# A change to a kernel

A Trainium2 kernel in raw Bass. Each change is traced through the code before it is run; then its result is given, and at the end why.

## The inputs

The reference program's inputs, by name, type and shape:

~~~text
L0_attn_x: float32 [16, 512, 128]
L0_attn_Wq: float32 [128, 128]
L0_attn_bq: float32 [128]
L0_attn_Wk: float32 [128, 128]
L0_attn_bk: float32 [128]
L0_attn_Wv: float32 [128, 128]
L0_attn_bv: float32 [128]
L0_attn_Wo: float32 [128, 128]
L0_attn_bo: float32 [128]
L0_attn_relative_k: float32 [255, 8]
L0_attn_relative_v: float32 [255, 8]
L0_ffn_router_w: float32 [128, 8]
L0_ffn_router_b: float32 [8]
L0_ffn_w1: float32 [8, 128, 256]
L0_ffn_b1: float32 [8, 256]
L0_ffn_w2: float32 [8, 256, 128]
L0_ffn_b2: float32 [8, 128]
L0_ffn_sw1: float32 [2, 128, 256]
L0_ffn_sb1: float32 [2, 256]
L0_ffn_sw2: float32 [2, 256, 128]
L0_ffn_sb2: float32 [2, 128]
~~~

## The kernel

This version passes the check below. Parts that the changes do not touch are left out, as marked.

~~~python
import math
from contextlib import ExitStack
import numpy as np
import concourse.bass as bass
from concourse import mybir
F32 = mybir.dt.float32
F16 = mybir.dt.float16
U32 = mybir.dt.uint32
U8 = mybir.dt.uint8
ALU = mybir.AluOpType
ACT = mybir.ActivationFunctionType
AX_X = mybir.AxisListType.X
P = 128
B, L, D = 16, 512, 128
H, DK = 16, 8
MAX_LEN = 128
NE, NS, HID = 8, 2, 256
EXPERTS = NS + NE
LN_EPS = 1e-5
SCALE = float(np.float32(1.0) / np.sqrt(DK).astype(np.float32))
PAIRS = B // 2
TOK = 2 * L
QT = 4
QUADS = 8
ROWS = QT * QUADS
STEPS = L // ROWS
RT = L // P
TILES = STEPS * QUADS
REL_K = 3 * QT * DK
RK_COLS = 2 * L - QT
RV_COLS = (L - ROWS) + L
NT = B * L // P
TPB = L // P
DUOS = QUADS // 2
ROUNDS = 2
# ... lines 36 to 40 left out
GROUP_STEPS = P // ROWS
FAR = 2
FAR_COLS = (RT - FAR) * P
KEYS = L + FAR_COLS
START = 1
W_SCALE = 64.0
# ... lines 47 to 50 left out
IDENT = 36
CONSTS = IDENT + P
# ... lines 53 to 58 stand in the diff
def up_bank(e, k):
    return (2 if e % 2 == 0 else 4) + k
# ... lines 61 to 64 left out
def attention_ffn(nc, x, w_qkv, cols, rows, wo_t, bo, rk_win, rv_win, rw, rb, w1, w2, b2,
                  sw1, sw2, sb2, b1_cols, consts, rel_scratch, out):
    with ExitStack() as ctx:
        def sb(name, shape, dt=F32):
            return ctx.enter_context(nc.sbuf_tensor(name, shape, dt))
        def sem(name):
            return ctx.enter_context(nc.semaphore(name))
        ps = ctx.enter_context(nc.psum_tensor("ps", [P, 8, 512], F32))
        x_pair = sb("x_pair", [P, 8, D])
        x_batch = x_pair[:, 0:TPB, :]
        attn_t = sb("attn_t", [P, B * L])
# ... lines 76 to 81 left out
        wq_s, wk_s, wv_s = (w_qkv_s[:, i, :] for i in range(3))
        wo_s = sb("wo_s", [P, D])
        cols_s, rows_s = sb("cols_s", [P, 3]), sb("rows_s", [P, 3, D])
        bq_col, bk_col, rk_last_col = (cols_s[:, i:i + 1] for i in range(3))
        bq_row, bv_row, rv_last_row = (rows_s[:, i, :] for i in range(3))
        bks_col, bk_far_col = sb("bks_col", [P, 1]), sb("bk_far_col", [P, 1])
        bo_row = sb("bo_row", [P, D])
        rk_split = sb("rk_split", [REL_K, RK_COLS], F16)
        rw_s = sb("rw_s", [P, NE])
        rw_split = sb("rw_split", [P, 2, NE], F16)
        rb_row = sb("rb_row", [P, NE])
        w1_h, w1_l = (sb(n, [P, EXPERTS, HID], F16) for n in ("w1_h", "w1_l"))
        w2_h, w2_l = (sb(n, [P, EXPERTS, 2, D], F16) for n in ("w2_h", "w2_l"))
        b1_s = sb("b1_s", [P, EXPERTS, 2])
        b2_s = sb("b2_s", [EXPERTS, D])
# ... lines 97 to 100 left out
        mv = sb("mv", [P, 8, 2])
        var_eps = sb("var_eps", [P, 8])
        rstd = sb("rstd", [P, 8])
        xn_t = sb("xn_t", [P, TOK])
        q_hi, q_lo = (sb(n, [P, TOK], F16) for n in ("q_hi", "q_lo"))
        k_lo = sb("k_lo", [P, 2, KEYS], F16)
        q_twice = sb("q_twice", [P, 2, TOK], F16)
        q_f = sb("q_f", [P, TOK])
        keys = [sb(f"keys{i}", [P, 8 * KEYS], F16) for i in range(2)]
        k_both = [a[:, 0:4 * KEYS].rearrange("p (h b c) -> p h b c", h=2, b=2) for a in keys]
        k_hi = [a[:, 4 * KEYS:6 * KEYS].rearrange("p (b c) -> p b c", b=2) for a in keys]
        k_swap = [a[:, 6 * KEYS:8 * KEYS].rearrange("p (b c) -> p b c", b=2) for a in keys]
# ... lines 113 to 116 left out
        q_lo_pair = sb("q_lo_pair", [P, 2, TOK], F16)
# ... lines 118 to 122 left out
        row_sum = [sb(f"row_sum{i}", [P, STEPS * QUADS]) for i in range(2)]
        inv_all = sb("inv_all", [P, 2, PAIRS * STEPS * QUADS], F16)
# ... lines 125 to 132 stand in the diff
        rel_o = sb("rel_o", [P, 4, 32])
        rel_t = sb("rel_t", [64, 2, P])
        spread_rows = [a[:, 0:QT * D].rearrange("p (l h d) -> p l h d", l=QT, h=H) for a in (q_hi, q_lo)]
        rel_nat = x_pair[:, TPB:2 * TPB, :].rearrange("p t (h d) -> p t h d", h=H)
        q_nat = x_pair[:].rearrange("p (b t) d -> p b (t d)", b=2)
        o_sum_t = xn_t[:, 0:L]
        x1 = q_f[:, 0:TPB * D].rearrange("p (t d) -> p t d", d=D)
# ... lines 140 to 161 left out
        halves = probs_t[0][:].rearrange("p q r c -> p (q r c)").bitcast(F16).rearrange("p (a s k c) -> p a s k c", a=2, s=SLOTS, k=2)
        hid_h, hid_l = halves[:, 0], halves[:, 1]
        hid = probs[:].rearrange("p (e k) c -> p e k c", e=SLOTS)
        loaded, w_loaded, ffn_loaded = sem("loaded"), sem("w_loaded"), sem("ffn_loaded")
        w_high, w_low = sem("w_high"), sem("w_low")
# ... lines 167 to 172 stand in the diff
        q_ready, k_ready, nat_ready = sem("q_ready"), sem("k_ready"), sem("nat_ready")
        nat_tr, q_split_low, v_ready = sem("nat_tr"), sem("q_split_low"), sem("v_ready")
        dve_link, ln_link, inv_link = sem("dve_link"), sem("ln_link"), sem("inv_link")
        k_low_ready, q_low_ready, v_far_ready = sem("k_low_ready"), sem("q_low_ready"), sem("v_far_ready")
        q_split_ready, q_rel_tr = sem("q_split_ready"), sem("q_rel_tr")
        q_rel_ready = sem("q_rel_ready")
        stat_ready, rv_landed = sem("stat_ready"), sem("rv_landed")
        score_done, max_done, exp_done, inv_done = sem("score_done"), sem("max_done"), sem("exp_done"), sem("inv_done")
        tr_done, evac_act, evac_dve = sem("tr_done"), sem("evac_act"), sem("evac_dve")
        av_done, rel_reduced, step_link = sem("av_done"), sem("rel_reduced"), sem("step_link")
        rel_tr, rel_t_ready = sem("rel_tr"), sem("rel_t_ready")
        rel_stored = (sem("rel_stored_even"), sem("rel_stored_odd"))
        rel_landed, rel_nat_tr, o_ready, wo_done = sem("rel_landed"), sem("rel_nat_tr"), sem("o_ready"), sem("wo_done")
        inv_t_done, pool_link = sem("inv_t_done"), sem("pool_link")
        spread_ready = sem("spread_ready")
        ffn_link, x1_var, x1_rstd = sem("ffn_link"), sem("x1_var"), sem("x1_rstd")
        hn_ready, hn_tr, h_ready = sem("hn_ready"), sem("hn_tr"), sem("h_ready")
        h_low, hid_high, hid_low = sem("h_low"), sem("hid_high"), sem("hid_low")
        gate_done, gap_ready, comb_ready = sem("gate_done"), sem("gap_ready"), sem("comb_ready")
        comb_tr, comb_t_ready, bias_done, bias_added = sem("comb_tr"), sem("comb_t_ready"), sem("bias_done"), sem("bias_added")
        up_done, gelu_done, down_done, y_used = sem("up_done"), sem("gelu_done"), sem("down_done"), sem("y_used")
        final_ready, stored = sem("final_ready"), sem("stored")
# ... lines 195 to 213 stand in the diff
            return ps[:, bank, :].bitcast(F16)[:, 0:n]
        @block.sync
        def _(sp):
            def load(dst, src):
                sp.dma_start(dst, src).then_inc(loaded, 16)
            def load_w(dst, src):
                sp.dma_start(dst, src).then_inc(w_loaded, 16)
            def load_ffn(dst, src):
                sp.dma_start(dst, src).then_inc(ffn_loaded, 16)
            x_rows = x.rearrange("(n t p) d -> n p t d", t=8, p=P)
            sp.dma_start(x_pair[:], x_rows[0, :, :, :]).then_inc(x_landed, 16)
            load(const[:], consts)
            load(w_qkv_s[:], w_qkv)
# ... lines 227 to 249 stand in the diff
                sp.dma_start(rv_step[:], blocks[:, :, 0:ROWS * DK]).then_inc(rv_landed, 16)
            def store_rel(pair, row, s):
                sp.wait_ge(rel_t_ready, START + pair * STEPS + s + 1)
# ... lines 253 to 261 stand in the diff
                        sp.dma_start(q_twice[64 * copy:64 * copy + 64, half, :], q_hi[64 * half:64 * half + 64, :]).then_inc(q_copies_landed, 16)
                sp.wait_ge(q_low_ready, START + pair * 2 + 2)
                for odd in range(2):
                    for half in range(2):
                        at = 64 * (half ^ odd)
                        sp.dma_start(q_lo_pair[at:at + 64, odd, :], q_lo[64 * half:64 * half + 64, :]).then_inc(q_copies_landed, 16)
            def copy_keys(pair, parity, b):
                sp.wait_ge(k_low_ready, START + pair * 2 + b + 1)
                for half in range(2):
                    for piece, source in enumerate((k_hi[parity], k_lo)):
                        sp.dma_start(k_both[parity][64 * piece:64 * piece + 64, half, b, :], source[64 * half:64 * half + 64, b, :]).then_inc(k_copies_landed, 16)
                    sp.dma_start(k_swap[parity][64 - 64 * half:128 - 64 * half, b, :], k_hi[parity][64 * half:64 * half + 64, b, :]).then_inc(k_copies_landed, 16)
            def pair_windows(pair, parity, first, ahead):
# ... lines 275 to 279 left out
                for s in range(STEPS):
                    if s:
                        value_window(pair, s - 1)
                    elif not first:
# ... lines 284 to 286 left out
                    elif not first:
                        store_rel(pair - 1, row_before, STEPS + s - 3)
# ... lines 289 to 295 stand in the diff
                            if b == 0:
                                sp.wait_ge(q_split_low, START + PAIRS * 2)
                                for half in rel_stored:
                                    sp.wait_ge(half, START + STEPS * 16)
                            else:
                                sp.wait_ge(rel_nat_tr, START + b)
                                sp.wait_ge(x1_var, START + b)
                            load_rows(b)
                        else:
                            load_sums(b, 2 * part - 2)
# ... lines 306 to 321 left out
            def store(b, slot):
                b = sp.snap(sp.to_reg(b))
                sp.wait_ge(final_ready, START + b + 1)
                sp.dma_start(out_rows[bass.ds(b, 1), :, :, :].rearrange("b p t d -> (b p) t d"), acc[:, slot, :, :]).then_inc(stored, 16)
            def load_next(b):
# ... lines 327 to 335 stand in the diff
                pair_windows(2 * i + 2, 0, False, True)
            pair_windows(PAIRS - 1, 1, False, False)
            value_window(PAIRS - 1, STEPS - 1)
            row_last = sp.snap(sp.to_reg((PAIRS - 1) * 32))
            for s in range(STEPS - 3, STEPS):
                store_rel(PAIRS - 1, row_last, s)
            for half in rel_stored:
                sp.wait_ge(half, START + PAIRS * STEPS * 16)
# ... lines 344 to 351 left out
        def _(pool):
# ... lines 353 to 367 left out
            def normalised(pair):
                pool.wait_ge(rstd_ready, START + pair + 1)
                for t in range(8):
                    nc.gpsimd.tensor_scalar(x_pair[:, t, :], x_pair[:, t, :], mv[:, t, 0:1], rstd[:, t:t + 1],
                                            ALU.subtract, ALU.mult).then_inc(xn_ready, 1)
            def low_queries(pair, b):
                pool.wait_ge(hi_ready, START + pair * 4 + 2 + b + 1)
                cols = slice(b * L, (b + 1) * L)
                nc.gpsimd.tensor_tensor(q_lo[:, cols], q_f[:, cols], q_hi[:, cols], ALU.subtract).then_inc(q_low_ready, 1)
# ... lines 377 to 389 left out
            def spread_low(s):
                for odd in range(2):
                    rows = q_lo_pair[:, odd, :].rearrange("p (b q o l) -> p b o q l", b=2, o=2, l=QT)[:, :, odd, s * DUOS:(s + 1) * DUOS, :]
# ... lines 393 to 403 left out
            def deviations_after(b):
                pool.wait_ge(x1_var, START + b + 1)
                nc.gpsimd.tensor_tensor(var_eps[:, 0:TPB], mv[:, 0:TPB, 1], eps[:], ALU.add).then_inc(pool_link, 1)
                nc.gpsimd.tensor_tensor(neg_mean[:], mv[:, 0:TPB, 0], minus_one[:], ALU.mult).then_inc(pool_link, 1)
                pool.wait_ge(pool_link, START + b * POOL_LINKS + 2)
                nc.gpsimd.tensor_tensor(rstd[:, 0:TPB], var_eps[:, 0:TPB], half_pow[:, 0:TPB], ALU.pow).then_inc(pool_link, 1)
                pool.wait_ge(pool_link, START + b * POOL_LINKS + 3)
                nc.gpsimd.tensor_tensor(shift[:], neg_mean[:], rstd[:, 0:TPB], ALU.mult).then_inc(x1_rstd, 1)
            def gate_exponentials(b):
                pool.wait_ge(gap_ready, START + b * 2 + 2)
                nc.gpsimd.tensor_tensor(e_pair[:, :, 1], e_const[:], gap[:], ALU.pow).then_inc(pool_link, 1)
                pool.wait_ge(pool_link, START + b * POOL_LINKS + 4)
                nc.gpsimd.tensor_tensor(e_sum[:], e_pair[:, :, 0], e_pair[:, :, 1], ALU.add).then_inc(pool_link, 1)
# ... lines 417 to 424 stand in the diff
                        spread_relative(s)
                        spread_high(s)
                        spread_low(s)
                    else:
                        spread_high(s)
                        spread_low(s)
                        if s == 0:
                            pool.wait_ge(q_rel_ready, START + pair * 4 + 4)
# ... lines 433 to 436 left out
                    if ahead and s == 8:
                        deviations(pair + 1)
                        normalised(pair + 1)
                    if ahead and s == 14:
                        split_low(pair + 1, 0)
                    if ahead and s == 15:
                        for b in range(2):
                            low_queries(pair + 1, b)
                        split_low(pair + 1, 1)
                    if not ahead and s == 12:
                        deviations_after(0)
# ... lines 448 to 457 stand in the diff
            for i in range(PAIRS // 2 - 1):
                pair_steps(2 * i + 1, False, True)
                pair_steps(2 * i + 2, False, True)
            pair_steps(PAIRS - 1, False, False)
            def gate_weights(b, slot):
                pool.wait_ge(pool_link, START + b * POOL_LINKS + 6)
                nc.gpsimd.tensor_tensor(prob2[:], e_pair[:], e_sum[:].unsqueeze(2).broadcast_to([P, TPB, 2]), ALU.mult).then_inc(pool_link, 1)
                pool.wait_ge(pool_link, START + b * POOL_LINKS + 7)
                nc.gpsimd.tensor_tensor(pick[:], pick[:], prob2[:].unsqueeze(3).broadcast_to([P, TPB, 2, NE]), ALU.mult).then_inc(pool_link, 1)
# ... lines 467 to 495 left out
        def _(act):
# ... lines 497 to 499 left out
            def plain_keys(pair, b, bank):
                act.wait_ge(proj_done, START + pair * 6 + b + 1)
                nc.scalar.activation(q_f[:, b * L:(b + 1) * L], ps[:, bank, :], ACT.Copy).then_inc(k_ready, 1)
            def high_keys(pair, parity, b):
                act.wait_ge(k_ready, START + pair * 2 + b + 1)
                plain = q_f[:, b * L:(b + 1) * L]
                nc.scalar.activation(k_hi[parity][:, b, FAR_COLS:KEYS], plain, ACT.Identity, bias=bks_col[:, 0:1])
                nc.scalar.activation(k_hi[parity][:, b, 0:FAR_COLS], plain[:, FAR * P:L], ACT.Identity, bias=bk_far_col[:, 0:1]).then_inc(hi_ready, 1)
            def natural_queries(pair, b, bank):
                act.wait_ge(nat_tr, START + pair * 2 + b + 1)
                nc.scalar.activation(q_nat[:, b, :], ps[:, bank, :], ACT.Copy).then_inc(nat_ready, 1)
            def queries(pair, b, bank):
                act.wait_ge(k_low_ready, START + pair * 2 + b + 1)
                act.wait_ge(proj_done, START + pair * 6 + 2 + b + 1)
                nc.scalar.activation(q_f[:, b * L:(b + 1) * L], ps[:, bank, :], ACT.Identity, bias=bq_col[:, 0:1]).then_inc(q_ready, 1)
# ... lines 515 to 520 stand in the diff
                act.wait_ge(q_rel_tr, START + pair * 4 + b * 2 + half + 1)
                nc.scalar.activation(q_rel[:, :, b * 2 + half, :], bank_h(bank, 8 * P)[0:REL_K, :].rearrange("k (h q) -> k q h", h=DK),
                                     ACT.Copy).then_inc(q_rel_ready, 1)
            def evacuate(pair, s, j):
                for q in (IN_ROUND * j + 2, IN_ROUND * j + 3):
                    act.wait_ge(tr_done, START + pair * TILES + s * QUADS + q + 1)
                    nc.scalar.activation(probs_t[s % 2][:, q, :, :].rearrange("p r c -> p (r c)"), ps[:, tr_bank(q), :], ACT.Copy).then_inc(evac_act, 1)
            def exponentials(pair, parity, s, j, first):
                if s or not first:
# ... lines 530 to 535 left out
            def normalised(b, slot):
                act.wait_ge(x1_rstd, START + b + 1)
                for t in range(TPB):
                    last = nc.scalar.activation(x1[:, t, :], acc[:, slot, t, :], ACT.Identity, bias=shift[:, t:t + 1], scale=rstd[:, t:t + 1])
                last.then_inc(hn_ready, 1)
# ... lines 541 to 544 left out
            def score_round(pair, parity, s, j, first, ahead):
# ... lines 546 to 559 left out
                if not ahead and (s, j) == (12, 0):
                    normalised(0, 0)
# ... lines 562 to 564 left out
                    evacuate(pair, s, 0)
                elif s:
# ... lines 567 to 572 stand in the diff
                    high_queries(pair + 1, s - 12)
# ... lines 574 to 581 stand in the diff
                for s in range(STEPS):
                    for j in range(ROUNDS):
                        score_round(pair, parity, s, j, first, ahead)
            def prepare_h(b, slot):
                act.wait_ge(hn_tr, START + b + 1)
                nc.scalar.activation(h_t[:, slot, :], ps[:, 0, :], ACT.Copy).then_inc(h_ready, 1)
                nc.scalar.activation(h_hi[:, slot, :], ps[:, 0, :], ACT.Copy).then_inc(h_ready, 1)
            def hidden(b, slot, e):
                n = slot * EXPERTS + e
                act.wait_ge(hid_low, SLOTS + b * EXPERTS + e - SLOTS + 1)
                for k in range(2):
                    act.wait_ge(up_done, START + b * 20 + e * 2 + k + 1)
                    nc.scalar.activation(hid[:, n % SLOTS, k, :], ps[:, up_bank(e, k), :], ACT.Gelu, bias=b1_s[:, e, k:k + 1],
                                         scale=1.0 / W_SCALE).then_inc(gelu_done, 1)
# ... lines 596 to 598 left out
            def batch(b, slot, ahead):
                for e in range(EXPERTS):
# ... lines 601 to 603 left out
                    if ahead and e == 6:
                        normalised(b + 1, 1 - slot)
                    if ahead and e == 7:
                        prepare_h(b + 1, 1 - slot)
# ... lines 608 to 630 stand in the diff
                pair_steps(2 * i + 2, 0, False, True)
            pair_steps(PAIRS - 1, 1, False, False)
# ... lines 633 to 640 left out
        def _(dve):
# ... lines 642 to 658 left out
            def aggregates(pair, n):
                dve.wait_ge(ln_link, START + pair * LN_LINKS + (2, 4, 8, 12)[n])
                nc.vector.memset(settled_rows[:, n:n + 1], 0.0)
                for t in (2 * n, 2 * n + 1):
                    nc.vector.bn_aggr(mv[:, t, :], stats[:, t, :]).then_inc(ln_link, 1)
            def variances(pair):
                dve.wait_ge(ln_link, START + (pair + 1) * LN_LINKS)
                nc.vector.tensor_scalar(var_eps[:], mv[:, :, 1], LN_EPS, None, ALU.add).then_inc(var_ready, 1)
            def low_keys(pair, parity, b):
                dve.wait_ge(hi_ready, START + pair * 4 + b + 1)
                plain = q_f[:, b * L:(b + 1) * L]
# ... lines 670 to 675 stand in the diff
                nc.vector.tensor_copy(q_split[:, b, :, 0, :, :], natural).then_inc(dve_link, 1)
                dve.wait_ge(dve_link, START + pair * 2 + b + 1)
                nc.vector.tensor_copy(q_split[:, b, :, 1, :, :], q_split[:, b, :, 0, :, :]).then_inc(q_split_ready, 1)
            def first_relative_queries(b, bank):
                dve.wait_ge(q_rel_tr, START + b * 2 + 2)
                nc.vector.tensor_copy(q_rel[:, :, b * 2 + 1, :],
                                      bank_h(bank, 8 * P)[0:REL_K, :].rearrange("k (h q) -> k q h", h=DK)).then_inc(q_rel_ready, 1)
            def values(pair, b, bank):
                dve.wait_ge(proj_done, START + pair * 6 + 5 + b)
# ... lines 685 to 715 left out
            def score_round(pair, parity, s, j, first, ahead):
# ... lines 717 to 748 left out
                else:
                    if products:
                        rel_out(*trailing)
                    evacuate(pair, s, 0)
# ... lines 753 to 758 stand in the diff
                    if (s, j) == (8, 1):
                        first_rows()
# ... lines 761 to 840 left out
            def reciprocals(pair, parity):
                dve.wait_ge(exp_done, START + (pair + 1) * TILES)
                nc.vector.reciprocal(row_sum[parity][:], row_sum[parity][:]).then_inc(inv_link, 1)
                high, low = (inv_all[:, a, bass.ds(pair * STEPS * QUADS, STEPS * QUADS)] for a in range(2))
# ... lines 845 to 848 left out
            def last_step(pair, parity):
# ... lines 850 to 856 left out
                rel_out(pair, s - 1)
                mask_products(pair, s)
# ... lines 859 to 867 stand in the diff
                        score_round(pair, parity, s, j, first, ahead)
            FFN_LINKS = 9
            def prepare_attention(b, link):
                dve.wait_ge(rel_nat_tr, START + b + 1)
                link(nc.vector.tensor_tensor(o_sum_t, ps[:, 0, :], attn_t[:, bass.ds(b * L, L)], ALU.add))
                link.wait()
                dve.wait_ge(inv_t_done, START + b + 1)
                nc.vector.tensor_tensor(by_query(o_sum_t), ps[:, 1, :].rearrange("p (l c) -> p l c", l=QT), by_query(o_sum_t), ALU.mult).then_inc(o_ready, 1)
            def prepare_residual(b, slot, link):
                dve.wait_ge(wo_done, START + b + 1)
                rows = acc[:, slot, :, :]
# ... lines 879 to 920 left out
            def batch(b, slot, ahead):
                link = Links(ffn_link, (b + 1) * FFN_LINKS)
                for e in range(EXPERTS):
                    expert(b, slot, e)
                    if ahead:
                        if e == 0:
                            prepare_attention(b + 1, link)
                        if e == 1:
                            dve.wait_ge(stored, START + (b + 1 - 1) * 16)
# ... lines 930 to 932 left out
                        if e == 5:
                            prepare_gates(b + 1, link)
# ... lines 935 to 955 stand in the diff
                if n:
# ... lines 957 to 971 stand in the diff
                pair_steps(2 * i + 2, 0, False, True)
            dve.wait_ge(ffn_loaded, 16 * FFN_LOADS)
# ... lines 974 to 980 stand in the diff
            last_step(PAIRS - 1, 1)
            for i in range(B // 2 - 1):
# ... lines 983 to 987 left out
        def _(pe):
            pe.wait_ge(loaded, 16 * LOADS)
            def round_read(pair, s, j, n):
                pe.wait_ge(exp_done, START + pair * TILES + s * QUADS + IN_ROUND * j + n)
            def piece_read(pair, piece):
# ... lines 993 to 1017 left out
                elif piece == "spread":
                    pe.wait_ge(o_ready, START + 1)
                elif piece == "output":
                    pe.wait_ge(ffn_link, START + 2)
                elif piece == "hidden":
                    pe.wait_ge(h_ready, START + 2)
                elif piece == "gates":
                    pe.wait_ge(ffn_link, START + 6)
            def next_scores_wait(pair, s, j, first, ahead):
                if (s, j) == (STEPS - 1, ROUNDS - 1) and not ahead:
# ... lines 1028 to 1033 stand in the diff
                if piece:
                    piece_read(pair, piece)
                round_read(pair, s, j, IN_ROUND)
# ... lines 1037 to 1040 left out
                elif not first:
# ... lines 1042 to 1050 left out
            def project_queries(pair, b, bank):
                nc.tensor.matmul(ps[:, bank, :], wq_s[:], xn_t[:, b * L:(b + 1) * L], start=True, stop=True).then_inc(proj_done, 1)
            def natural_queries(pair, b, bank):
                pe.wait_ge(q_ready, START + pair * 2 + b + 1)
                for l in range(QT):
                    rows = q_f[:, b * L:(b + 1) * L].rearrange("p (q l) -> p l q", l=QT)[:, l, :]
# ... lines 1057 to 1168 left out
            def score_round(pair, parity, s, j, first, ahead):
# ... lines 1170 to 1215 left out
                elif not first:
# ... lines 1217 to 1219 left out
                    nc.tensor.transpose(ps[:, TR_BANKS[1], 0:P], ident, ident)
            def last_step(pair):
                s = STEPS - 1
# ... lines 1223 to 1229 stand in the diff
                rel_transposes(pair, s - 1)
                up(0, 0, 1)
# ... lines 1232 to 1235 left out
            def pair_steps(pair, parity, first, ahead):
                for s in range(STEPS):
                    for j in range(ROUNDS):
# ... lines 1239 to 1299 left out
            def down(b, slot, e):
# ... lines 1301 to 1306 left out
                for t in range(TPB):
                    for k in range(2):
                        rows = slice(t * P, (t + 1) * P)
# ... lines 1310 to 1314 left out
            def batch(b, slot, ahead, after):
                for e in range(EXPERTS):
# ... lines 1317 to 1331 left out
                        prepare_comb(b, slot)
                    if e == 3:
# ... lines 1334 to 1353 stand in the diff
            for i in range(PAIRS // 2 - 1):
                pair_steps(2 * i + 1, 1, False, True)
# ... lines 1356 to 1358 left out
            pe.wait_ge(rel_t_ready, START + PAIRS * STEPS)
            pe.wait_ge(inv_done, START + PAIRS)
# ... lines 1361 to 1365 left out
def relative_windows(table_k, table_v):
    n = 2 * MAX_LEN - 1
    def at(apart):
        index = apart + MAX_LEN - 1
        return np.clip(np.where(index < 0, index + n, index), 0, n - 1)
    rows, cols = np.arange(QT)[:, None], np.arange(RK_COLS)[None, :]
    keys = table_k[at(cols - (L - QT) - rows)]
    rk = np.ascontiguousarray(keys.transpose(0, 2, 1).reshape(QT * DK, RK_COLS))
    part, cols = np.arange(P)[:, None], np.arange(RV_COLS)[None, :]
# ... lines 1375 to 1413 left out
~~~

## The check

Each version is built for the chip and then run in the instruction-level simulator with its race detector on. The run must end, and the outputs must be finite and agree with the reference within bounds. A version can fail by a data race, a semaphore race, a deadlock, NaN or inf, wrong values, a read of memory that it has not written, or a refusal by the build. The simulator fills memory that was never written with NaN and refuses most reads of bytes that still belong to an earlier tile.

## Change 1, to the kernel above

~~~diff
--- before.py
+++ after.py
@@ -53,6 +53,11 @@
 AHEAD = {(8, 0): "rows0", (8, 1): "rows1", (9, 0): "keys0", (9, 1): "keys1", (11, 1): "queries0", (12, 0): "natural0",
          (12, 1): "queries1", (13, 0): "natural1", (13, 1): "relative00", (14, 0): "relative01", (14, 1): "relative10",
          (15, 0): "relative11"}
+CHUNKS = 2 * EXPERTS
+IN_PAIR = 5
+def chunk_in(pair, s, first_step):
+    n = pair * IN_PAIR + s - first_step
+    return n if first_step <= s < first_step + IN_PAIR and n < CHUNKS else None
 OWN = {(0, 1): "values0", (1, 0): "values1"}
 FIRST_LOADS = {1: (0, 0), 2: (0, 1), 3: (0, 2), 11: (1, 0), 12: (1, 1), 13: (1, 2)}
 FIRST = {(7, 0): "sums", (7, 1): "spread", (8, 0): "output", (12, 1): "hidden", (13, 1): "gates"}
@@ -125,8 +130,8 @@
         head_rows, head_scaled = sb("head_rows", [P, 2, H]), sb("head_scaled", [P, 2, H])
         probs = sb("probs", [P, QUADS, L])
         probs_t = [sb(f"probs_t{i}", [P, QUADS, RT, P]) for i in range(2)]
-        w1_s = probs[:, 0:5, :].rearrange("p a c -> p (a c)").rearrange("p (e h) -> p e h", e=EXPERTS)
-        w2_s = probs_t[0][:, 0:5, :, :].rearrange("p a r c -> p (a r c)").rearrange("p (e k d) -> p e k d", e=EXPERTS, k=2)
+        w1_s = attn_t[:, 3 * TOK:3 * TOK + EXPERTS * HID].rearrange("p (e h) -> p e h", e=EXPERTS)
+        w2_s = attn_t[:, 3 * TOK + EXPERTS * HID:3 * TOK + 2 * EXPERTS * HID].rearrange("p (e k d) -> p e k d", e=EXPERTS, k=2)
         rk3 = probs[0:REL_K, 5:7, :].rearrange("p a c -> p (a c)")[:, 0:RK_COLS]
         v_masked = sb("v_masked", [P, 2 * ROWS, 4])
         r_masked = sb("r_masked", [P, 8, QT, DK])
@@ -167,6 +172,7 @@
         setup_dve = sem("setup_dve")
         setup_pool = sem("setup_pool")
         x_landed, q_copies_landed, k_copies_landed = sem("x_landed"), sem("q_copies_landed"), sem("k_copies_landed")
+        first_q_landed, first_k_landed, rk_high = sem("first_q_landed"), sem("first_k_landed"), sem("rk_high")
         x_batch_landed = sem("x_batch_landed")
         var_ready, rstd_ready, xn_ready, xn_tr = sem("var_ready"), sem("rstd_ready"), sem("xn_ready"), sem("xn_tr")
         xn_t_ready, proj_done, hi_ready = sem("xn_t_ready"), sem("proj_done"), sem("hi_ready")
@@ -195,19 +201,20 @@
         LOADS = 5
         W_LOADS = 6
         FFN_LOADS = 7
-        SETUP_DVE = 10
+        SETUP_FIRST, SETUP_DVE = 6, 9
         SETUP_POOL = 11
         POOL_LINKS = 10
         STAT_OPS = 4
         COPIES = 8
         KEY_COPIES = 12
-        counted = (bias_added, h_low, hid_high, ln_link, inv_link, q_copies_landed, k_copies_landed, x_batch_landed, av_done, bias_done, comb_ready, comb_t_ready, comb_tr, dve_link,
-                   evac_act, evac_dve, exp_done, ffn_link, final_ready, gap_ready, gate_done,
-                   gelu_done, h_ready, hi_ready, hn_ready, hn_tr, inv_done, max_done,
-                   o_ready, k_low_ready, q_low_ready, v_far_ready, proj_done, q_ready, k_ready, nat_ready, nat_tr, q_split_low, v_ready, q_rel_ready, q_rel_tr, q_split_ready, rel_reduced, rel_landed,
-                   rel_nat_tr, *rel_stored, rel_t_ready, rel_tr, rstd_ready, rv_landed, score_done,
-                   stat_ready, step_link, stored, tr_done, up_done, var_ready, pool_link, spread_ready, inv_t_done,
-                   wo_done, x1_rstd, x1_var, xn_ready, xn_t_ready, xn_tr, y_used)
+        counted_first = (ln_link, var_ready, rstd_ready, xn_ready, xn_tr, xn_t_ready, proj_done, q_ready, hi_ready, nat_tr, nat_ready, dve_link, k_ready, q_low_ready, k_low_ready,
+                   q_split_ready, q_split_low, q_rel_tr, q_rel_ready)
+        counted = (bias_added, h_low, hid_high, inv_link, q_copies_landed, k_copies_landed, x_batch_landed, av_done, bias_done, comb_ready, comb_t_ready, comb_tr,                    evac_act, evac_dve, exp_done, ffn_link, final_ready, gap_ready, gate_done,
+                   gelu_done, h_ready, hn_ready, hn_tr, inv_done, max_done,
+                   o_ready, v_far_ready, v_ready, rel_reduced, rel_landed,
+                   rel_nat_tr, *rel_stored, rel_t_ready, rel_tr, rv_landed, score_done,
+                   stat_ready, step_link, stored, tr_done, up_done, pool_link, spread_ready, inv_t_done,
+                   wo_done, x1_rstd, x1_var, y_used)
         counted_back = (down_done, hid_low)
         block = ctx.enter_context(nc.Block())
         def bank_h(bank, n):
@@ -227,23 +234,29 @@
             load(cols_s[:], cols)
             load(rows_s[:].rearrange("p a d -> p (a d)"), rows.partition_broadcast(P))
             load(rk3, rk_win)
+            for semaphore in counted_first:
+                sp.sem_inc(semaphore, START)
+            sp.sem_inc(x_landed, START)
             for semaphore in counted:
                 sp.sem_inc(semaphore, START)
             for semaphore in counted_back:
                 sp.sem_inc(semaphore, SLOTS)
-            sp.sem_inc(x_landed, START)
-            load_w(w1_s[:, 0:NS, :], sw1.rearrange("e d h -> d e h"))
-            load_w(w1_s[:, NS:, :], w1.rearrange("e d h -> d e h"))
-            for k in range(2):
-                load_w(w2_s[:, 0:NS, k, :], sw2[:, k * P:(k + 1) * P, :].rearrange("e h d -> h e d"))
-                load_w(w2_s[:, NS:, k, :], w2[:, k * P:(k + 1) * P, :].rearrange("e h d -> h e d"))
-            load_ffn(wo_s[:], wo_t)
-            load_ffn(rw_s[:], rw)
-            for dst, src in ((bo_row, bo), (rb_row, rb)):
-                load_ffn(dst[:], src.partition_broadcast(P))
-            load_ffn(b1_s[:], b1_cols)
-            load_ffn(b2_s[0:NS, :], sb2)
-            load_ffn(b2_s[NS:, :], b2)
+            def load_weights(s):
+                if s == 1:
+                    load_w(w1_s[:, 0:NS, :], sw1.rearrange("e d h -> d e h"))
+                    load_w(w1_s[:, NS:, :], w1.rearrange("e d h -> d e h"))
+                if s in (2, 3):
+                    k = s - 2
+                    load_w(w2_s[:, 0:NS, k, :], sw2[:, k * P:(k + 1) * P, :].rearrange("e h d -> h e d"))
+                    load_w(w2_s[:, NS:, k, :], w2[:, k * P:(k + 1) * P, :].rearrange("e h d -> h e d"))
+                if s == 4:
+                    load_ffn(wo_s[:], wo_t)
+                    load_ffn(rw_s[:], rw)
+                    for dst, src in ((bo_row, bo), (rb_row, rb)):
+                        load_ffn(dst[:], src.partition_broadcast(P))
+                    load_ffn(b1_s[:], b1_cols)
+                    load_ffn(b2_s[0:NS, :], sb2)
+                    load_ffn(b2_s[NS:, :], b2)
             def value_window(pair, s):
                 blocks = rv_win[:, ROWS * DK * s:ROWS * DK * s + RT * P * DK].rearrange("p (t c) -> p t c", t=RT)
                 sp.wait_ge(av_done, START + pair * STEPS + s)
@@ -253,9 +266,26 @@
                 for half in range(2):
                     cols = slice((2 * s + half) * P, (2 * s + half + 1) * P)
                     sp.dma_start(rel_scratch[bass.ds(row, 32), cols], rel_t[32 * half:32 * half + 32, s % 2, :]).then_inc(rel_stored[s % 2], 16)
-            def copy_queries(pair, first):
-                if not first:
-                    sp.wait_ge(stat_ready, START + pair * STEPS * STAT_OPS)
+            def first_queries(cols, landed):
+                def part(rows):
+                    return rows.rearrange("p (b c) -> p b c", b=2)[:, :, cols]
+                sp.wait_ge(hi_ready, START + 2)
+                for half in range(2):
+                    for copy in range(2):
+                        sp.dma_start(part(q_twice[64 * copy:64 * copy + 64, half, :]), part(q_hi[64 * half:64 * half + 64, :])).then_inc(landed, 16)
+                sp.wait_ge(q_low_ready, START + 2)
+                for odd in range(2):
+                    for half in range(2):
+                        at = 64 * (half ^ odd)
+                        sp.dma_start(part(q_lo_pair[at:at + 64, odd, :]), part(q_lo[64 * half:64 * half + 64, :])).then_inc(landed, 16)
+            def first_keys(b, cols, landed):
+                sp.wait_ge(k_low_ready, START + b + 1)
+                for half in range(2):
+                    for piece, source in enumerate((k_hi[0], k_lo)):
+                        sp.dma_start(k_both[0][64 * piece:64 * piece + 64, half, b, cols], source[64 * half:64 * half + 64, b, cols]).then_inc(landed, 16)
+                    sp.dma_start(k_swap[0][64 - 64 * half:128 - 64 * half, b, cols], k_hi[0][64 * half:64 * half + 64, b, cols]).then_inc(landed, 16)
+            def copy_queries(pair):
+                sp.wait_ge(stat_ready, START + pair * STEPS * STAT_OPS)
                 sp.wait_ge(hi_ready, START + pair * 4 + 4)
                 for half in range(2):
                     for copy in range(2):
@@ -289,7 +319,9 @@
                     if ahead and s in (11, 12):
                         copy_keys(pair + 1, 1 - parity, s - 11)
                     if ahead and s == STEPS - 2:
-                        copy_queries(pair + 1, False)
+                        copy_queries(pair + 1)
+                    if first:
+                        load_weights(s)
                     if not ahead and s in FIRST_LOADS:
                         b, part = FIRST_LOADS[s]
                         if part == 0:
@@ -327,9 +359,12 @@
                 sp.wait_ge(rel_nat_tr, START + b)
                 sp.wait_ge(x1_var, START + b)
                 load_rel(b)
+            first_queries(slice(0, P), first_q_landed)
             for b in range(2):
-                copy_keys(0, 0, b)
-            copy_queries(0, True)
+                first_keys(b, slice(0, L), first_k_landed)
+            first_queries(slice(P, L), q_copies_landed)
+            for b in range(2):
+                first_keys(b, slice(L, KEYS), k_copies_landed)
             pair_windows(0, 0, True, True)
             for i in range(PAIRS // 2 - 1):
                 pair_windows(2 * i + 1, 1, False, True)
@@ -417,8 +452,13 @@
                 pool.wait_ge(pool_link, START + b * POOL_LINKS + 5)
                 nc.gpsimd.tensor_tensor(e_sum[:], e_sum[:], minus_one[:], ALU.pow).then_inc(pool_link, 1)
             def pair_steps(pair, first, ahead):
-                pool.wait_ge(q_copies_landed, START + (pair + 1) * COPIES * 16)
+                if first:
+                    pool.wait_ge(first_q_landed, COPIES * 16)
+                else:
+                    pool.wait_ge(q_copies_landed, START + (pair + 1) * COPIES * 16)
                 for s in range(STEPS):
+                    if first and s == GROUP_STEPS:
+                        pool.wait_ge(q_copies_landed, START + COPIES * 16)
                     if s >= 2 or not first:
                         pool.wait_ge(score_done, START + (pair * STEPS + s - 1) * QUADS)
                     if s == STEPS - 1:
@@ -448,10 +488,7 @@
                     if not ahead and s == 15:
                         gate_exponentials(0)
             deviations(0)
-            normalised(0)
-            pool.wait_ge(setup_dve, SETUP_DVE)
-            for b in range(2):
-                low_queries(0, b)
+            pool.wait_ge(setup_dve, SETUP_FIRST)
             for b in range(2):
                 split_low(0, b)
             pair_steps(0, True, True)
@@ -515,6 +552,17 @@
             def high_queries(pair, b):
                 act.wait_ge(q_ready, START + pair * 2 + b + 1)
                 nc.scalar.activation(q_hi[:, b * L:(b + 1) * L], q_f[:, b * L:(b + 1) * L], ACT.Copy).then_inc(hi_ready, 1)
+            def first_high_queries(b):
+                act.wait_ge(q_ready, START + b + 1)
+                nc.scalar.activation(q_hi[:, b * L:(b + 1) * L], q_f[:, b * L:(b + 1) * L], ACT.Copy).then_inc(hi_ready, 1)
+            def first_high_keys(b, bank):
+                act.wait_ge(proj_done, START + 2 + b + 1)
+                nc.scalar.activation(k_hi[0][:, b, FAR_COLS:KEYS], ps[:, bank, :], ACT.Identity, bias=bks_col[:, 0:1]).then_inc(k_ready, 1)
+                nc.scalar.activation(k_hi[0][:, b, 0:FAR_COLS], ps[:, bank, FAR * P:L], ACT.Identity, bias=bk_far_col[:, 0:1]).then_inc(hi_ready, 1)
+            def high_weights(n):
+                act.wait_ge(w_loaded, 32 if n < EXPERTS else 16 * W_LOADS)
+                high, weights = (w1_h[:, n, :], w1_s[:, n, :]) if n < EXPERTS else (w2_h[:, n - EXPERTS, :, :], w2_s[:, n - EXPERTS, :, :])
+                nc.scalar.activation(high, weights, ACT.Copy, scale=W_SCALE).then_inc(w_high, 1)
             def relative_queries(pair, b, half, bank, first):
                 if not first:
                     act.wait_ge(stat_ready, START + (pair * STEPS - 1) * STAT_OPS + 1)
@@ -567,6 +615,9 @@
                     evacuate(pair, s - 1, 1)
                 elif not first:
                     evacuate(pair - 1, STEPS - 1, 1)
+                chunk = chunk_in(pair, s, 3)
+                if j == 0 and chunk is not None:
+                    high_weights(chunk)
                 if ahead and s == 10:
                     high_keys(pair + 1, 1 - parity, j)
                 if ahead and j == 1 and s in (12, 13):
@@ -574,8 +625,6 @@
             def last_step(pair):
                 s = STEPS - 1
                 evacuate(pair, s, 1)
-            def high_weights(high, weights):
-                nc.scalar.activation(high[:], weights, ACT.Copy, scale=W_SCALE).then_inc(w_high, 1)
             def pair_steps(pair, parity, first, ahead):
                 if not first:
                     act.wait_ge(inv_done, START + pair - 1)
@@ -608,23 +657,19 @@
             def prepare_weights(b):
                 act.wait_ge(comb_tr, START + b + 1)
                 nc.scalar.activation(comb_t[:], bank_h(0, L)[0:3 * 32, :], ACT.Copy).then_inc(comb_t_ready, 1)
+            act.wait_ge(loaded, 16 * LOADS)
+            nc.scalar.activation(rk_split[:], rk3, ACT.Copy).then_inc(rk_high, 1)
             for half in range(2):
                 rows_t(0, half, half)
-            act.wait_ge(loaded, 16 * LOADS)
-            act.wait_ge(setup_dve, SETUP_DVE)
+            act.wait_ge(setup_dve, SETUP_FIRST)
             for b in range(2):
-                plain_keys(0, b, 2 + b)
-                high_keys(0, 0, b)
-            for b in range(2):
-                queries(0, b, 4 + b)
-                high_queries(0, b)
+                first_high_queries(b)
             for b in range(2):
                 natural_queries(0, b, 6 + b)
+                first_high_keys(b, 2 + b)
             for b in range(2):
                 relative_queries(0, b, 0, 2 * b, True)
-            act.wait_ge(w_loaded, 16 * W_LOADS)
-            high_weights(w1_h, w1_s)
-            high_weights(w2_h, w2_s)
+            act.wait_ge(setup_dve, SETUP_DVE)
             pair_steps(0, 0, True, True)
             for i in range(PAIRS // 2 - 1):
                 pair_steps(2 * i + 1, 1, False, True)
@@ -670,6 +715,30 @@
                 nc.vector.scalar_tensor_tensor(k_lo[:, b, FAR_COLS:KEYS], plain, bks_col[:, 0:1], k_hi[parity][:, b, FAR_COLS:KEYS], ALU.add, ALU.subtract)
                 nc.vector.scalar_tensor_tensor(k_lo[:, b, 0:FAR_COLS], plain[:, FAR * P:L], bk_far_col[:, 0:1], k_hi[parity][:, b, 0:FAR_COLS],
                                                ALU.add, ALU.subtract).then_inc(k_low_ready, 1)
+            def first_normalised():
+                dve.wait_ge(rstd_ready, START + 1)
+                for t in range(8):
+                    nc.vector.tensor_scalar(x_pair[:, t, :], x_pair[:, t, :], mv[:, t, 0:1], rstd[:, t:t + 1],
+                                            ALU.subtract, ALU.mult).then_inc(xn_ready, 1)
+            def first_queries(b, bank):
+                dve.wait_ge(proj_done, START + b + 1)
+                nc.vector.tensor_scalar(q_f[:, b * L:(b + 1) * L], ps[:, bank, :], bq_col, None, ALU.add).then_inc(q_ready, 1)
+            def first_low_queries(b):
+                dve.wait_ge(hi_ready, START + b + 1)
+                cols = slice(b * L, (b + 1) * L)
+                nc.vector.tensor_tensor(q_lo[:, cols], q_f[:, cols], q_hi[:, cols], ALU.subtract).then_inc(q_low_ready, 1)
+            def first_low_keys(b, bank):
+                dve.wait_ge(hi_ready, START + 2 + b + 1)
+                nc.vector.scalar_tensor_tensor(k_lo[:, b, FAR_COLS:KEYS], ps[:, bank, :], bks_col[:, 0:1], k_hi[0][:, b, FAR_COLS:KEYS], ALU.add, ALU.subtract)
+                nc.vector.scalar_tensor_tensor(k_lo[:, b, 0:FAR_COLS], ps[:, bank, FAR * P:L], bk_far_col[:, 0:1], k_hi[0][:, b, 0:FAR_COLS],
+                                               ALU.add, ALU.subtract).then_inc(k_low_ready, 1)
+            def low_weights(n):
+                dve.wait_ge(w_high, n + 1)
+                if n < EXPERTS:
+                    high, low, weights = w1_h[:, n, :], w1_l[:, n, :], w1_s[:, n, :]
+                else:
+                    high, low, weights = w2_h[:, n - EXPERTS, :, :], w2_l[:, n - EXPERTS, :, :], w2_s[:, n - EXPERTS, :, :]
+                nc.vector.scalar_tensor_tensor(low, weights, W_SCALE, high, ALU.mult, ALU.subtract).then_inc(w_low, 1)
             def split_queries(pair, b):
                 dve.wait_ge(nat_ready, START + pair * 2 + b + 1)
                 natural = q_nat[:, b, :].rearrange("p (l h d) -> p h l d", l=QT, d=DK)
@@ -753,6 +822,9 @@
                     evacuate(pair, s, 1)
                 if (s, j) == (0, 1) and not first:
                     reciprocals(pair - 1, 1 - parity)
+                chunk = chunk_in(pair, s, 7)
+                if j == 1 and chunk is not None:
+                    low_weights(chunk)
                 if not ahead:
                     if (s, j) == (3, 1):
                         spread_heads()
@@ -859,9 +931,6 @@
                 reduce_relative(pair, s)
                 reduce_values(pair, s)
                 rel_out(pair, s)
-            def low_weights(n, weights, high, low):
-                dve.wait_ge(w_high, n + 1)
-                nc.vector.scalar_tensor_tensor(low[:], weights, W_SCALE, high[:], ALU.mult, ALU.subtract).then_inc(w_low, 1)
             def pair_steps(pair, parity, first, ahead):
                 for s in range(STEPS):
                     for j in range(ROUNDS):
@@ -935,21 +1004,22 @@
                     if e == 3:
                         second_biases(b, slot)
                 assert not ahead or link.n == FFN_LINKS, link.n
-            def setup():
+            def first_setup():
                 dve.wait_ge(loaded, 16 * LOADS)
+                nc.vector.tensor_scalar(wk_s[:], wk_s[:], SCALE, None, ALU.mult).then_inc(setup_dve, 1)
+                nc.vector.tensor_scalar(bks_col[:], bk_col[:], SCALE, None, ALU.mult).then_inc(setup_dve, 1)
                 nc.vector.tensor_copy(mask8h[:], const[:, M8:M8 + DK]).then_inc(setup_dve, 1)
                 nc.vector.tensor_copy(mask4h[:], m4.unsqueeze(2).broadcast_to([P, QT, DK])).then_inc(setup_dve, 1)
                 nc.vector.tensor_copy(identh[:], ident).then_inc(setup_dve, 1)
-                nc.vector.tensor_copy(rk_split[:], rk3).then_inc(setup_dve, 1)
-                nc.vector.tensor_scalar(wk_s[:], wk_s[:], SCALE, None, ALU.mult).then_inc(setup_dve, 1)
-                nc.vector.tensor_scalar(bks_col[:], bk_col[:], SCALE, None, ALU.mult).then_inc(setup_dve, 1)
+                dve.wait_ge(setup_dve, 2)
+                nc.vector.tensor_tensor(bk_far_col[:], bks_col[:], rk_last_col[:], ALU.add).then_inc(setup_dve, 1)
+            def setup():
                 nc.vector.tensor_reduce(head_rows[:].rearrange("p b (a h) -> p (b a) h", a=2),
                                         ident.rearrange("p (c l h) -> p c h l", l=QT, h=DK), op=ALU.add, axis=AX_X).then_inc(setup_dve, 1)
-                dve.wait_ge(setup_dve, 7)
-                nc.vector.tensor_tensor(bk_far_col[:], bks_col[:], rk_last_col[:], ALU.add).then_inc(setup_dve, 1)
+                dve.wait_ge(setup_dve, SETUP_FIRST + 1)
                 nc.vector.tensor_scalar(head_scaled[:], head_rows[:], 1.0 / INV_SCALE, None, ALU.mult).then_inc(setup_dve, 1)
+                dve.wait_ge(rk_high, 1)
                 nc.vector.tensor_tensor(rk_split[32:64, :], rk3[32:64, :], rk_split[32:64, :], ALU.subtract).then_inc(setup_dve, 1)
-                dve.wait_ge(setup_dve, SETUP_DVE)
                 dve.wait_ge(setup_pool, SETUP_POOL)
             for n in range(4):
                 statistics(0, n)
@@ -957,15 +1027,19 @@
                     aggregates(0, n - 1)
             aggregates(0, 3)
             variances(0)
+            first_setup()
+            first_normalised()
+            for b in range(2):
+                first_queries(b, 4 + b)
+            for b in range(2):
+                first_low_queries(b)
+            for b in range(2):
+                split_queries(0, b)
+                first_low_keys(b, 2 + b)
             setup()
             for b in range(2):
-                low_keys(0, 0, b)
-            for b in range(2):
-                split_queries(0, b)
-            for b in range(2):
                 first_relative_queries(b, 2 * b + 1)
-            low_weights(0, w1_s, w1_h, w1_l)
-            low_weights(1, w2_s, w2_h, w2_l)
+            dve.wait_ge(setup_dve, SETUP_DVE)
             pair_steps(0, 0, True, True)
             for i in range(PAIRS // 2 - 1):
                 pair_steps(2 * i + 1, 1, False, True)
@@ -974,7 +1048,7 @@
             for row in (0, 1):
                 nc.vector.tensor_scalar(b2_split[32 * row:32 * row + EXPERTS, :], b2_s[:], W_SCALE, None, ALU.mult).then_inc(w_low, 1)
             nc.vector.tensor_scalar(rw_split[:, 0, :], rw_s[:], W_SCALE, None, ALU.mult).then_inc(w_low, 1)
-            dve.wait_ge(w_low, 5)
+            dve.wait_ge(w_low, CHUNKS + 3)
             nc.vector.scalar_tensor_tensor(b2_split[64:64 + EXPERTS, :], b2_s[:], W_SCALE, b2_split[0:EXPERTS, :], ALU.mult, ALU.subtract).then_inc(w_low, 1)
             nc.vector.scalar_tensor_tensor(rw_split[:, 1, :], rw_s[:], W_SCALE, rw_split[:, 0, :], ALU.mult, ALU.subtract).then_inc(w_low, 1)
             pair_steps(PAIRS - 1, 1, False, False)
@@ -1028,6 +1102,8 @@
                     return
                 if j == ROUNDS - 1:
                     pe.wait_ge(stat_ready, START + (pair * STEPS + s + 2) * STAT_OPS)
+                if first and (s, j) == (GROUP_STEPS - 1, ROUNDS - 1):
+                    pe.wait_ge(k_copies_landed, START + KEY_COPIES * 16)
                 if (s, j) == (STEPS - 1, ROUNDS - 1):
                     pe.wait_ge(k_copies_landed, START + (pair + 2) * KEY_COPIES * 16)
                 piece = piece_in(s, j, ahead)
@@ -1223,7 +1299,7 @@
                 value_products(pair, s - 1, 1)
                 relative_products(pair, s - 1, 1)
                 transposes(pair, s, 1, False)
-                pe.wait_ge(w_low, 7)
+                pe.wait_ge(w_low, CHUNKS + 5)
                 up(0, 0, 0)
                 value_products(pair, s, 0)
                 relative_products(pair, s, 0)
@@ -1334,20 +1410,21 @@
                         second_biases(b, ahead)
             for half in range(2):
                 rows_t(0, half, half)
-            pe.wait_ge(setup_dve, SETUP_DVE)
+            pe.wait_ge(setup_dve, SETUP_FIRST)
+            for b in range(2):
+                pe.wait_ge(xn_t_ready, START + b + 1)
+                project_queries(0, b, 4 + b)
             for b in range(2):
                 project_keys(0, b, 2 + b)
-            for b in range(2):
-                project_queries(0, b, 4 + b)
-            for b in range(2):
                 natural_queries(0, b, 6 + b)
             for half in range(2):
                 relative_queries(0, 0, half, half)
-            pe.wait_ge(k_ready, START + 2)
+            pe.wait_ge(k_low_ready, START + 2)
             for half in range(2):
                 relative_queries(0, 1, half, 2 + half)
             pe.wait_ge(q_rel_ready, START + 4)
-            pe.wait_ge(k_copies_landed, START + KEY_COPIES * 16)
+            pe.wait_ge(setup_dve, SETUP_DVE)
+            pe.wait_ge(first_k_landed, KEY_COPIES * 16)
             pe.wait_ge(stat_ready, START + STAT_OPS)
             nc.tensor.transpose(ps[:, TR_BANKS[1], 0:P], ident, ident)
             pair_steps(0, 0, True, True)
~~~

### Trace

1. Diff inventory, in order.
- Constants: `CHUNKS`=20, `IN_PAIR`=5, `chunk_in`.
- `w1_s`, `w2_s` move from `probs`/`probs_t[0]` to `attn_t`.
- New semaphores `first_q_landed`, `first_k_landed`, `rk_high`. `SETUP_FIRST`=6, `SETUP_DVE`=9. `counted` is split in two.
- SP: `x_landed` is raised between the two lists. Weight loads move to pair 0, s=1..4. `first_queries`/`first_keys` copy in two parts.
- Pool: waits on `first_q_landed`, then on `q_copies_landed` at s=4. Its first normalisation and low queries go.
- ACT: `rk_split`, first high queries/keys, `high_weights(chunk)` from s=3.
- DVE: first normalise/queries/low parts, `low_weights(chunk)` from s=7, setup in two halves, threshold 23 on `w_low` (25 is PE's).
- PE: `k_copies_landed` wait at (3,1), new start order in banks 0..7.

2. Space and overlap in `attn_t`. It has 16*512 = 8192 columns. `w1_s` covers 3072..5631 and `w2_s` 5632..8191, an exact fit. Chunk n lies at 3072+256n. ACT reads n=0..4 in pair 0, 5..9 in pair 1, 10..14 in pair 2, 15..19 in pair 3; DVE does so at s=7..11 of the same pairs. By the `pair * TOK` layout, pair 3 would fill 3072..4095 (chunks 0..3), pair 4 chunks 4..7, pair 7 chunks 16..19. Each chunk is read in an earlier pair, except that pair 3 also reads 15..19, which lie outside its own columns. The writer of `attn_t` is left out; the layout leaves no collision visible.

3. Are all counted semaphores still raised? Going through the old tuple name by name, each falls in `counted_first` or `counted`: `ln_link`, `dve_link`, `hi_ready`, `var_ready`, `rstd_ready`, `proj_done` and the q/k/nat/xn names except `q_copies_landed` and `k_copies_landed` in the first, the rest in the second. `x_landed` is raised after the first list, so the work behind `x_landed` sees those raised. The second list precedes the SP copies, and PE and Pool enter pair 0 only through `first_k_landed` and `first_q_landed`. That closes the early use visible here.

4. Setup counts. `first_setup`: wk, bks, mask8h, mask4h, identh = 5, `bk_far_col` = 6 = `SETUP_FIRST`. `bk_far_col` waits for 2, which are the first two DVE increments in order. `setup`: `head_rows` 7, wait 7, `head_scaled` 8, `rk_split` 9 = `SETUP_DVE`. The `rk_split` subtraction waits `rk_high` from the ACT copy, and PE waits `SETUP_DVE` before scores.

5. First-pair PSUM. Queries go to banks 4,5, keys to 2,3, natural to 6,7. For keys, do ACT and DVE read bank 2 at once? DVE waits `hi_ready >= START + 2 + b + 1`, raised by the second ACT read of that bank, after the first in ACT's FIFO. ACT may then be in bank 3 while DVE is in 2. PE rewrites 2,3 only after `k_low_ready, START + 2`. Banks 0,1 are free once `xn_t_ready` has reached START+2. Closed.

6. Deadlock at the start? PE projects queries → DVE `q_ready` → PE natural → ACT `nat_ready` → DVE `split_queries` → Pool `split_low` → PE relative. DVE low keys b needs ACT high keys b, which follows natural b on ACT; PE issues keys b before natural b. DVE `first_relative_queries(1)` needs PE's second relative pair, which needs `k_low_ready` 2, already given. No cycle.

7. Partial copies. Queries 0..127 per batch serve steps 0..3 (32 rows each); Pool waits for the rest at s=4. Keys 0..511 of 768 contain far tiles 2,3 (columns 0..255) and near tiles 0,1 (256..511), which fits `FAR` = 2 for the first row group. PE's wait for the rest is in `next_scores_wait` at (3,1), ahead of step 4. Separate semaphores carry the first parts, so those waits count only their own DMAs.

8. `w_low`: 20 chunks + 3 = 23, + 2 = 25; all from DVE in order. `w_high` comes from ACT alone, and DVE waits n+1. Both agree.

9. `w_loaded`. Increments: s=1 issues two DMAs into `w1_s`; s=2 two into `w2_s`; s=3 two more, 96 in total, all on this one semaphore. The wait is `act.wait_ge(w_loaded, 32 if n < EXPERTS else 16 * W_LOADS)`, first executed by ACT in pair 0 at (3,0) for chunk 0. Question: can 32 be made of something other than the two w1 loads?

10. Between s=1 and s=2 SP waits in `value_window(0, 1)` for `av_done >= START + 1`, a PE event of the attention steps; nothing printed has SP wait on `w_loaded`. ACT's first `w_loaded` wait is at s=3, so it cannot hold SP back at s=2. Hence DMAs 3 and 4 can be in flight with 1 and 2. The Trainium skill on DMA says completion is not FIFO per issuing engine, and that two in-flight DMAs sharing a semaphore let early engine completions of the later one fill the count. Example: DMA 1 gives 16, DMA 2 gives 12, DMA 3 gives 4: 32 is reached while four engines' share of `w1_s` is unwritten. By that wait alone ACT would then read `w1_s[:, n, :]` for n≥2 without order.

11. Is there another edge covering it? `high_weights` has only this wait; `low_weights` rests on `w_high`. The 96 threshold first applies at n=10, pair 2. The old code waited `16 * W_LOADS` before any weight read, and that wait is lost for chunks 0..9. Other printed DMA waits (`loaded` 80, `ffn_loaded` 112, `k_copies_landed` 193 before the next keys) take whole counts; `rel_stored` is split by parity. None of these waits closes this one.

12. Weighing. Arithmetic and start order hold; the exposed place is the wait for 32 on a semaphore that the w2 loads also raise. The timing likely lets the w1 loads land, so values would come out right, but a detector following happens-before should see that different increments can meet the wait. An unordered read of `w1_s` would be the same fault's consequence; the semaphore report is expected first.

Verdict before the run: it fails with a semaphore race (chance of passing: 14 in 100).

### Result

The version passed the check.

## Why change 1 passed

A near version failed with a semaphore race:

~~~text
SemaphoreRace: DVE (I-9736) waits for semaphore $128 ln_link >= 3, which can be met by SP (I-59) (incremented it to 1), DVE (I-9731) (incremented it to 2), DVE (I-9732) (incremented it to 3) and also by DVE (I-9731) (incremented it to 2), DVE (I-9732) (incremented it to 3), DVE (I-9733) (incremented it to 4), DVE (I-9734) (incremented it to 5): on hardware the wait may pass after either.
~~~

From that version to this one:

~~~diff
--- before.py
+++ after.py
@@ -208,6 +208,7 @@
         COPIES = 8
         KEY_COPIES = 12
-        counted = (ln_link, var_ready, rstd_ready, xn_ready, xn_tr, xn_t_ready, proj_done, q_ready, hi_ready, nat_tr, nat_ready, dve_link, k_ready, q_low_ready, k_low_ready,
-                   q_split_ready, q_split_low, q_rel_tr, q_rel_ready, bias_added, h_low, hid_high, inv_link, q_copies_landed, k_copies_landed, x_batch_landed, av_done, bias_done, comb_ready, comb_t_ready, comb_tr,                    evac_act, evac_dve, exp_done, ffn_link, final_ready, gap_ready, gate_done,
+        counted_first = (ln_link, var_ready, rstd_ready, xn_ready, xn_tr, xn_t_ready, proj_done, q_ready, hi_ready, nat_tr, nat_ready, dve_link, k_ready, q_low_ready, k_low_ready,
+                   q_split_ready, q_split_low, q_rel_tr, q_rel_ready)
+        counted = (bias_added, h_low, hid_high, inv_link, q_copies_landed, k_copies_landed, x_batch_landed, av_done, bias_done, comb_ready, comb_t_ready, comb_tr,                    evac_act, evac_dve, exp_done, ffn_link, final_ready, gap_ready, gate_done,
                    gelu_done, h_ready, hn_ready, hn_tr, inv_done, max_done,
                    o_ready, v_far_ready, v_ready, rel_reduced, rel_landed,
@@ -229,5 +230,4 @@
             x_rows = x.rearrange("(n t p) d -> n p t d", t=8, p=P)
             sp.dma_start(x_pair[:], x_rows[0, :, :, :]).then_inc(x_landed, 16)
-            sp.sem_inc(x_landed, START)
             load(const[:], consts)
             load(w_qkv_s[:], w_qkv)
@@ -235,4 +235,7 @@
             load(rows_s[:].rearrange("p a d -> p (a d)"), rows.partition_broadcast(P))
             load(rk3, rk_win)
+            for semaphore in counted_first:
+                sp.sem_inc(semaphore, START)
+            sp.sem_inc(x_landed, START)
             for semaphore in counted:
                 sp.sem_inc(semaphore, START)
~~~

The new start order lets DVE begin as soon as `x_landed` permits, while SP is still raising the count semaphores by `START`. `aggregates(0, 0)` waits for `ln_link >= START + 2`, which is 3. In the near version `sp.sem_inc(x_landed, START)` stood directly after the load of `x_pair`, before `ln_link` was raised. The message shows both ways to reach 3: SP's increment and two from DVE (I-9731, I-9732), or DVE's increments alone, its second list naming I-9731 to I-9734. I-9736 is likely that `aggregates` wait.

Here `for semaphore in counted_first` comes first and `sp.sem_inc(x_landed, START)` follows, so work gated on the complete `x_landed` count sees `ln_link` at 1. The second list can follow because PE and Pool enter pair 0 behind SP's later copies. The rule behind the message: an increment that a wait does not count, but that can help to meet it in place of one that it counts, must be ordered after the wait or after the increments that the wait counts.

The split weight wait, `w_loaded` at 32, also passed. The run does not show why. The Trainium skill's DMA page states the hazard for the chip: a later DMA's engine increments can fill an earlier count.

The trace in hindsight. Step 3 visited the place that mattered and closed it correctly: `x_landed` is raised after the first list. Step 12 went wrong as a forecast. From "ACT's first `w_loaded` wait is at s=3, so it cannot hold SP back at s=2" steps 9 to 11 argued a chip hazard, and step 12 then assumed that the checker orders nothing between DMAs of one queue. No printed line or message supported that assumption. Only the chip side rests on the DMA page. The printed code could show that the four loads come from one issuing engine and in order, w1 first, with 32 being exactly the first two, but issue order alone does not order their increments. The passing version still has the wait at 32. The arithmetic of steps 2, 4, 7 and 8 recounts correctly, but the exception in step 2 is none: by the same layout chunks 15..19 are filled in pairs 6 and 7, so their reads in pair 3 also come in an earlier pair.

To carry over. When start-up work is moved earlier, check that every semaphore counted from `START` is raised before the increment that releases its first user. For a partial count on a semaphore shared by DMAs in flight, judge the chip by the DMA page and keep that verdict apart from the checker's.
